# Gated causal convolution layer followed by a routed expert feed-forward network

A Trainium2 kernel in raw Bass, and a series of changes to it. Each change is traced through the code, then its result is given.

The kernel walks over G groups of 128 rows in `stages`: the first four and the last two are unrolled, the rest run in a `Fori` of pairs, and many buffers have two slots indexed by `u`. In each stage PE convolves with `strip` into `y_bank`, DVE multiplies and computes the scale and bias of each normalisation, GpSimd adds head terms, ACT evacuates PSUM, normalises and writes the normalised rows with `xn2_out`, and SP moves data. Routing then gives every row a place, GpSimd scatters the rows from `xn_rows` into `sorted_x`, and tiles of 128 sorted rows pass through the gate, up and down matrices of their expert. Each float32 operand of the convolution and expert matmuls is split into a high and a low part. All ordering between engines is by hand-counted semaphores such as `s_xnc`, `s_scat`, `s_xtr`, `s_xT` and `s_hid`.

## The inputs

The reference program's inputs, by name, type and shape:

~~~text
x: float32 [8, 256, 512]
fside_S2_0: float32 [256]
ctx_2048: float32 [8, 256, 512]
g_xattn: float32 [1]
g_ffn: float32 [1]
L0_xattn_k: float32 [32, 512]
L0_ffn_router_w: float32 [512, 8]
L0_ffn_gate_w: float32 [8, 512, 1024]
L0_ffn_up_w: float32 [8, 512, 1024]
L0_ffn_down_w: float32 [8, 1024, 512]
~~~

## The kernel

This version passes the check below. Parts that the changes do not touch are left out, as marked.

~~~python
import concourse.bass as bass
from concourse import mybir
from contextlib import ExitStack
def flamingo_layer_kernel(
    nc: bass.Bass,
    x_rows: bass.AP,
    x_back: bass.AP,
    ctx_cols: bass.AP,
    ctx_back: bass.AP,
    skip: bass.AP,
    g_xattn: bass.AP,
    g_ffn: bass.AP,
    k: bass.AP,
    router_w: bass.AP,
    gate_w: bass.AP,
    up_w: bass.AP,
    down_w: bass.AP,
    out: bass.AP,
):
    f32 = mybir.dt.float32
    f32r = mybir.dt.float32r
    i32 = mybir.dt.int32
    bf16 = mybir.dt.bfloat16
    ALU = mybir.AluOpType
    ACT = mybir.ActivationFunctionType
    AX = mybir.AxisListType.X
    P = 128
    G, _, L = x_rows.shape
    H = k.shape[0]
    J = 8
    NB = P // (2 * J)
    LB = L // P
    COL = NB * J * J
    E, _, I = gate_w.shape
    IB = I // P
    TILES = G + E + 1
    G1 = G - 2
    SPARE = 2
    GS = G - 6
    SPACE = G1 + E + SPARE * E
    FILL = 3
    EPS = 1e-5
    ROWS = G * P
    NOBODY = 2 * ROWS
    KPAD = P + L
    ROW = L + 16
    CH = 4
    CW = LB * I // CH
    MW = CH * CW
    kparts = nc.dram_tensor("kparts", [H, 2, KPAD], f32)
    x2_dram = nc.dram_tensor("x2_dram", [G, P, L], f32)
    sorted_x = nc.dram_tensor("sorted_x", [FILL * (G - 2) * P, ROW], f32)
# ... lines 53 to 199 left out
    with ctx:
        def sem(name):
            return ctx.enter_context(nc.semaphore(name))
        psum = [ctx.enter_context(nc.psum_tensor(f"bank{n}", [P, 512], f32)) for n in range(4)]
        pairs = [ctx.enter_context(nc.psum_tensor(f"pair{n}", [P, 1024], f32)) for n in range(2)]
# ... lines 205 to 280 left out
        def wait(eng, s, value):
            if isinstance(value, int) and value <= 0:
                return
            eng.wait_ge(s, value)
        def stages(eng, body):
            for g in range(4):
                body(g, g % 2, g // 2)
            with eng.Fori(2, G // 2 - 1) as pair:
                body(2 * pair, 0, pair)
                body(2 * pair + 1, 1, pair)
            body(G - 2, 0, G // 2 - 1)
            body(G - 1, 1, G // 2 - 1)
        def blk(g, size=1):
            if isinstance(g, int):
                return slice(g * size, (g + 1) * size)
            return bass.ds(g * size, size)
        def known(g, test):
            return test(g) if isinstance(g, int) else True
        s_ready = [sem(f"s_ready_{n}") for n in ("gate", "up", "down")]
# ... lines 300 to 305 left out
        def raw_chunk(kind, c):
            return raw[:, c, :] if kind < 2 else raw[:, c, :].rearrange("p (k n) -> p k n", k=2)
        GATE, UP, DOWN = range(3)
        ROUTE_STEPS = (4, 20, 24, 28, 41)
        def step(dve, n, instruction):
            instruction.then_inc(s_route, 1)
            dve.wait_ge(s_route, n)
        def pick_experts(dve, part, a, b):
            n = 0 if part == 0 else ROUTE_STEPS[1]
            V = nc.vector
# ... lines 316 to 325 left out
        def count_first(pe):
            pe.wait_ge(s_kv, 2 * G)
            pe.wait_ge(s_hot, 1)
            nc.tensor.matmul(v_bank[:, 0:(G1 + 1) * E], upper_b[:, :],
                             hot[:, 0:G1 + 1, :].rearrange("p g e -> p (g e)"), start=True, stop=False)
            for g in range(G1):
                nc.tensor.matmul(v_bank[:, (g + 1) * E:(G1 + 1) * E], ones_b[:, :],
                                        hot[:, g, :].unsqueeze(1).broadcast_to([P, G1 - g, E]),
                                        start=False, stop=False)
            for g in range(GS):
                last = nc.tensor.matmul(taken_bank, ones_b[:, :], hot[:, g, :], start=False, stop=(g == GS - 1))
            last.then_inc(s_cnt, 1)
# ... lines 338 to 346 left out
        def places_first(dve):
            n = ROUTE_STEPS[0]
            V = nc.vector
# ... lines 350 to 372 left out
        def choose(dve, groups):
            for g in groups:
                nc.vector.tensor_scalar(chosen[:, g, :], count_up[:, :], pos_f[:, g:g + 1], None, ALU.is_equal)\
                    .then_inc(s_choice, 1)
        def places_last(dve):
            n = ROUTE_STEPS[2]
            V = nc.vector
# ... lines 380 to 390 left out
        def tile_table(dve):
            n = ROUTE_STEPS[3]
            V = nc.vector
# ... lines 394 to 417 left out
            V.tensor_copy(tile_q[:, :], tq_f[0:1, 0:TILES]).then_inc(s_tab, 1)
        def scatter(eng, groups):
            for g in groups:
                nc.gpsimd.indirect_dma_start(
                    out=sorted_x[:, :], out_offset=bass.IndirectOffsetOnAxis(ap=pos[:, g:g + 1], axis=0),
                    in_=xn_rows[:, g * (L + 1):g * (L + 1) + ROW], in_offset=None).then_inc(s_scat, 16)
        def load_matrix(eng, kind, e, before=None, q_before=0):
            for c in range(CH):
                if before is not None:
                    eng.wait_ge(s_ready[before], q_before * CH + (c + 1))
                eng.dma_start(raw_chunk(kind, c), weight_chunk(kind, e, c)).then_inc(s_wraw[c], 16)
        def slot_parts(kind, slot, c):
# ... lines 430 to 434 left out
        def first_raw(kind, c):
            return raw[:, c, :] if kind == GATE else up_raw[c][:, :]
        def first_high_parts(act, kind, chunks):
            for c in chunks:
                act.wait_ge(s_wraw[c] if kind == GATE else s_wup[c], 16)
                nc.scalar.activation(slot_parts(kind, 0, c)[0], first_raw(kind, c), ACT.Copy).then_inc(s_whi, 1)
        def first_low_parts(dve, kind, chunks):
            for c in chunks:
                hi, lo = slot_parts(kind, 0, c)
                dve.wait_ge(s_whi, kind * CH + c + 1)
                nc.vector.tensor_tensor(lo, first_raw(kind, c), hi.bitcast(f32), ALU.subtract)\
                    .then_inc(s_ready[kind], 1)
# ... lines 447 to 480 left out
        FIRST = 5
# ... lines 482 to 490 left out
        def half_of(t, n):
            return t[:, n * (LB // 2):(n + 1) * (LB // 2), :].rearrange("p b t -> p (b t)")
        def flat(t):
            return t[:, :, :].rearrange("p b t -> p (b t)")
        with nc.Block() as block:
            @block.sync
            def _(eng):
                def rows(dram, g):
                    return dram[blk(g), :, :].rearrange("o p n -> (o p) n")
                def load_x(g, u, n):
                    wait(eng, s_xn, g - 1)
                    eng.dma_start(x_in[:, u, :], rows(x_back, g)).then_inc(s_x[u], 16)
                def load_cK(g, u):
                    wait(eng, s_kv, 2 * (g - 1))
                    eng.dma_start(cK[:, u, :], rows(ctx_back, g)).then_inc(s_cK[u], 16)
                def load_cT(g, u):
                    wait(eng, s_p, (g - 1) * 2 * LB)
                    wait(eng, s_skp, g - 1)
                    eng.dma_start(cT[:, u, :], rows(ctx_cols, g)).then_inc(s_c[u], 16)
                def load_t(g, u):
                    wait(eng, s_y, g * 2 * LB - 2 * LB)
                    back = bass.AP(kparts, 4 * g * KPAD + 1, [[1, P], [KPAD, 4], [1, L]])
                    eng.dma_start(strip[u][:, :, :].bitcast(f32), back).then_inc(s_t[u], 16)
                def load_t_first():
                    for hh, done in enumerate((s_tfirst, s_t[0])):
                        back = bass.AP(kparts, 2 * hh * KPAD + 1, [[1, P], [KPAD, 2], [1, L]])
                        eng.dma_start(strip[0][:, 2 * hh:2 * hh + 2, :].bitcast(f32), back).then_inc(done, 16)
                def store_x2(g, u):
                    eng.wait_ge(s_x2, g + 1)
                    eng.dma_start(rows(x2_dram, g), x_res[:, u, :]).then_inc(s_x2st[u], 16)
                def fill_rows(g):
                    eng.dma_start(sorted_x[blk(g - 1, FILL * P), :].rearrange("(k p) n -> p k n", p=P),
                                  fill[:, :].unsqueeze(1).broadcast_to([P, FILL, ROW])).then_inc(s_zfill, 16)
                def stage(g, u, n):
                    if known(g, lambda g: g < G - 2):
# ... lines 526 to 571 left out
                load_matrix(eng, UP, 1, GATE, 1)
                def load_three(q, before, q_before):
                    load_matrix(eng, GATE, q + 2, before, q_before)
                    load_matrix(eng, UP, q + 2, GATE, q + 2)
                    load_matrix(eng, DOWN, q + 1, UP, q + 2)
# ... lines 577 to 583 left out
            def _(eng):
                nc.gpsimd.memset(fill[:, 0:L], 0.0).then_inc(s_const, 1)
                nc.gpsimd.memset(fill[:, L:ROW], float(NOBODY)).then_inc(s_const, 1)
                nc.gpsimd.memset(ident[:, :], 0.0).then_inc(s_const, 1)
                nc.gpsimd.memset(ones[:, :], 1.0).then_inc(s_const, 1)
                nc.gpsimd.memset(ones_b[:, :], 1.0).then_inc(s_const, 1)
                eng.wait_ge(s_const, 5)
# ... lines 591 to 629 left out
                def second_low():
                    some = slice(LB * COL // 2, LB * COL)
                    eng.wait_ge(s_khi, 2)
                    nc.gpsimd.tensor_tensor(kv_lo[0][:, 1, some], kv[:, 1, some],
                                            kv_hi[0][:, 1, some].bitcast(f32), ALU.subtract).then_inc(s_klo, 1)
                def skip_last(g, u, n):
                    eng.wait_ge(s_skc, g + 1)
                    eng.wait_ge(s_c[u], 16 * (n + 1))
                    wait(eng, s_att, g - 1)
                    nc.gpsimd.tensor_tensor(
                        prod[u][:, J, :].rearrange("p (a h j) -> p a h j", h=2, j=J),
                        cT[:, u, :].rearrange("p (a h j) -> p a h j", h=2, j=J),
                        skip_w[:, u, :, :].unsqueeze(3).broadcast_to([P, LB * NB, 2, J]), ALU.mult)\
                        .then_inc(s_skp, 1)
                def add_pairs(g, u):
                    eng.wait_ge(s_p, (g + 1) * 2 * LB)
                    nc.gpsimd.tensor_tensor(prod[u][:, 0:J // 2, :], prod[u][:, 0:J // 2, :],
                                            prod[u][:, J // 2:J, :], ALU.add).then_inc(s_add, 1)
                def add_half_pairs(g, u, hh):
                    eng.wait_ge(s_p, g * 2 * LB + (hh + 1) * LB)
                    terms = prod[u][:, 0:J, :].rearrange("p i (a r) -> p i a r", r=2 * J)[:, :, :, hh * J:(hh + 1) * J]
                    nc.gpsimd.tensor_tensor(terms[:, 0:J // 2], terms[:, 0:J // 2], terms[:, J // 2:J], ALU.add)\
                        .then_inc(s_add, 1)
                def before_conv(g, u):
                    for hh in range(2):
                        if isinstance(g, int) and g == 0 and hh == 0:
                            eng.wait_ge(s_small, 32)
                            eng.wait_ge(s_klo, 1)
                        skip_first(g, u, hh)
                        if isinstance(g, int) and g == 0:
                            if hh == 1:
                                second_low()
                        else:
                            kv_low(g, u, hh)
                        if isinstance(g, int) and g == 1 and hh == 0:
                            add_half_pairs(0, 0, 0)
                def stage(g, u, n):
                    if isinstance(g, int) and g == 1:
                        add_half_pairs(0, 0, 1)
                    elif known(g, lambda g: g >= 2):
                        add_pairs(g - 1, 1 - u)
                    if known(g, lambda g: g >= 1):
                        skip_last(g - 1, 1 - u, n - 1 + u)
                    if known(g, lambda g: g < G - 1):
                        before_conv(g + 1, 1 - u)
                before_conv(0, 0)
                stages(eng, stage)
                skip_last(G - 1, 1, G // 2 - 1)
                add_half_pairs(G - 1, 1, 0)
                eng.wait_ge(s_pos, 1)
                eng.wait_ge(s_xnc, G1 + 1)
                eng.wait_ge(s_zfill, 16 * (G - 2))
                scatter(eng, range(G1))
                eng.wait_ge(s_pos, 2)
                eng.wait_ge(s_xnc, G)
                scatter(eng, range(G1, G))
                one = ones[:, 0:1]
                def after(place, *waits):
                    for s, value in waits:
                        wait(eng, s, value)
                    nc.gpsimd.tensor_tensor(mark_pool[:, place:place + 1], one, one, ALU.mult)
                def low_x(t):
                    eng.wait_ge(s_xT, t + 1)
                    if not isinstance(t, int):
                        nc.gpsimd.tensor_tensor(flat(xT_lo), xT_raw[:, :], flat(xT_hi).bitcast(f32),
                                                ALU.subtract).then_inc(s_xlo, 1)
                    wait(eng, s_held, t)
                    nc.gpsimd.tensor_tensor(id_next[:, :], xs[:, L:L + 1], one, ALU.mult).then_inc(s_next, 1)
                def out_rows(t):
                    eng.wait_ge(s_ys, t + 1)
                    eng.wait_ge(s_x2s, 16 * (t + 1))
# ... lines 701 to 706 left out
                def tile(t):
                    eng.wait_ge(s_next, t + 1)
                    nc.gpsimd.tensor_tensor(id_held[:, :], id_next[:, :], one, ALU.mult).then_inc(s_held, 1)
                    if not isinstance(t, int):
                        eng.wait_ge(s_silu, t + 1)
                        eng.wait_ge(s_upc, t + 1)
                        nc.gpsimd.tensor_tensor(hid[:, :], hid[:, :], mid[:, :], ALU.mult).then_inc(s_hid, 1)
                    low_x(t + 1)
                    if known(t, lambda t: t > 0):
                        out_rows(t - 1)
                    eng.wait_ge(s_hT, t + 1)
                    nc.gpsimd.tensor_tensor(flat(hT_lo), mid[:, :], flat(hT_hi).bitcast(f32), ALU.subtract)\
                        .then_inc(s_hlo, 1)
                    after(0, (s_held, t + 1), (s_out, 16 * t))
                    nc.gpsimd.tensor_copy(id_rows[:, :], id_held[:, :]).then_inc(s_ids, 1)
                    after(2, (s_ids, t + 1))
                    nc.gpsimd.indirect_dma_start(
                        out=x2s[:, :], out_offset=None, in_=x2_dram[:, :, :].rearrange("g p n -> (g p) n"),
                        in_offset=bass.IndirectOffsetOnAxis(ap=id_rows[:, 0:1], axis=0),
                        bounds_check=ROWS - 1, oob_is_err=False).then_inc(s_x2s, 16)
# ... lines 727 to 733 left out
                last, prior = tiles(eng, tile)
                after(0, (s_next, last + 1), (s_ready[DOWN], E * CH))
                nc.gpsimd.tensor_copy(id_end[:, :], id_next[:, :]).then_inc(s_id_end, 1)
                nc.gpsimd.memset(x2s_end[:, :], 0.0).then_inc(s_id_end, 1)
# ... lines 738 to 751 left out
            def _(act):
                def root1(g):
                    act.wait_ge(s_var1, g + 1)
                    nc.scalar.activation(sd1[:, :], ve1[:, :], ACT.Sqrt).then_inc(s_sd1, 1)
                def norm(dst, src, rs, nb, done):
                    nc.scalar.activation(dst, src, ACT.Identity, bias=nb[:, 0:1], scale=rs[:, 0:1]).then_inc(done, 1)
                def norm1(g, u):
                    act.wait_ge(s_nb1, g + 1)
                    wait(act, s_vtr, g)
                    norm(xn[:, :], x_in[:, u, :], rs1, nb1, s_xn)
                def norm2(g, u):
                    act.wait_ge(s_nb2, g + 1)
                    wait(act, s_x2tr, g - 1)
                    wait(act, s_xnc, g - 1)
                    norm(xn2[:, u, :], x_res[:, u, :], rs2, nb2, s_xn2)
                def xn2_out(g, u):
                    act.wait_ge(s_xn2, g + 1)
                    nc.scalar.activation(xn_all[:, blk(g), 0:L].rearrange("p o n -> p (o n)"), xn2[:, u, :],
                                         ACT.Copy).then_inc(s_xnc, 1)
                def k_high():
                    act.wait_ge(s_kin, 16)
                    nc.scalar.activation(k_hi[:, :], k_raw[:, :], ACT.Copy).then_inc(s_khalf, 1)
                def kv_high(g, u, hh):
                    h = 2 * g + hh
                    act.wait_ge(s_kv, h + 1)
                    wait(act, s_y, (h - 3) * LB)
                    nc.scalar.activation(kv_hi[u][:, hh, :], kv[:, hh, :], ACT.Copy).then_inc(s_khi, 1)
                def logits_out(g):
                    act.wait_ge(s_log, g + 1)
# ... lines 781 to 784 left out
                def skip_out(g, u):
                    act.wait_ge(s_skf, g + 1)
                    wait(act, s_skp, g - 1)
                    nc.scalar.activation(skip_w[:, u, :, :].rearrange("p a h -> p (a h)"), skip_bank, ACT.Copy)\
                        .then_inc(s_skc, 1)
                def root2(g):
                    act.wait_ge(s_var2, g + 1)
                    nc.scalar.activation(sd2[:, :], ve2[:, :], ACT.Sqrt).then_inc(s_sd2, 1)
# ... lines 793 to 830 left out
                for hh in range(2):
                    for n, (outer, done) in enumerate(((s_kv0, s_khi0), (s_kv, s_khi))):
                        some = slice(n * LB * COL // 2, (n + 1) * LB * COL // 2)
                        act.wait_ge(outer, hh + 1)
                        nc.scalar.activation(kv_hi[0][:, hh, some], kv[:, hh, some], ACT.Copy).then_inc(done, 1)
                act.wait_ge(s_gates, 32)
                nc.scalar.activation(tanh_x[:, :], tanh_x[:, :], ACT.Tanh).then_inc(s_tanh, 1)
# ... lines 838 to 841 left out
                act.wait_ge(s_y, G * 2 * LB)
                first_high_parts(act, UP, range(CH))
                root2(G - 1)
                norm2(G - 1, 1)
                xn2T_out(G - 1)
                xn2_out(G - 1, 1)
                logits_out(G - 1)
                nc.scalar.activation(mark_act[:, :], ones[:, 0:1], ACT.Silu)
                for n, (turned, done) in enumerate(((s_xtr0, s_xT0), (s_xtr, s_xT))):
                    act.wait_ge(turned, 1)
                    nc.scalar.activation(half_of(xT_hi_first, n), picked[n][:, 0:L // 2], ACT.Copy)\
                        .then_inc(done, 1)
                def load(t):
                    if not isinstance(t, int) or t > 1:
                        act.wait_ge(s_next, t)
                    at = at_one[0:1, 0:1] if isinstance(t, int) and t == 1 else tile_at[0:1, blk(t)]
                    place = bass.ds(act.value_load(at, min_val=0,
                                                   max_val=(FILL * (G - 2) - 1) * P), P)
                    act.dma_start(xs[:, :], sorted_x[place, 0:L + 1]).then_inc(s_xs, 16)
                def x_parts(t):
                    act.wait_ge(s_xtr, t + 1)
                    nc.scalar.activation(flat(xT_hi), x_bank[:, :], ACT.Copy)
                    wait(act, s_xlo, t)
                    nc.scalar.activation(xT_raw[:, :], x_bank[:, :], ACT.Copy).then_inc(s_xT, 1)
                def out_tile(t):
                    act.wait_ge(s_down, t + 1)
                    wait(act, s_out, 16 * t)
                    nc.scalar.activation(ys[:, :], out_bank[:, :], ACT.Copy, scale=tanh_f[:, 0:1]).then_inc(s_ys, 1)
                def tile(t):
                    if not isinstance(t, int):
                        act.wait_ge(s_gate, t + 1)
                        nc.scalar.activation(hid[:, :], gate_bank[:, :], ACT.Silu).then_inc(s_silu, 1)
                    if isinstance(t, int):
                        act.wait_ge(s_xtr, 2)
                        nc.scalar.activation(flat(xT_hi), x_bank[:, :], ACT.Copy).then_inc(s_xT, 1)
                        act.wait_ge(s_hid, 1)
                        nc.scalar.activation(mark_act[:, :], ones[:, 0:1], ACT.Copy).then_inc(s_upc, 1)
                    else:
                        act.wait_ge(s_up, t + 1)
                        wait(act, s_hlo, t)
                        nc.scalar.activation(mid[:, :], up_bank[:, :], ACT.Copy).then_inc(s_upc, 1)
                        x_parts(t + 1)
                    if known(t, lambda t: t > 0):
                        out_tile(t - 1)
                    load(t + 2)
                    act.wait_ge(s_htr, t + 1)
                    act.wait_ge(s_hid, t + 1)
                    for n in range(2):
                        nc.scalar.activation(hT_hi[:, n * LB:(n + 1) * LB, :].rearrange("p b t -> p (b t)"),
                                             h_bank[n][:, :], ACT.Copy)
                    for n in range(2):
                        last = nc.scalar.activation(mid[:, n * 512:(n + 1) * 512], h_bank[n][:, :], ACT.Copy)
                    last.then_inc(s_hT, 1)
                act.wait_ge(s_gate, 1)
                nc.scalar.activation(hid[:, :], gate_bank[:, :], ACT.Silu).then_inc(s_silu, 1)
                act.wait_ge(s_scat, 16 * G)
                act.wait_ge(s_one, 1)
                load(1)
                act.dma_start(id_first[:, :], sorted_x[0:P, L:ROW]).then_inc(s_id_first, 16)
                last, prior = tiles(act, tile)
                act.wait_ge(s_gate, last + 1)
                nc.scalar.activation(hid[:, :], gate_bank[:, :], ACT.Silu).then_inc(s_silu, 1)
                act.wait_ge(s_htr, last + 1)
                for n in range(2):
                    nc.scalar.activation(hT_hi_end[:, n * LB:(n + 1) * LB, :].rearrange("p b t -> p (b t)"),
                                         h_bank[n][:, :], ACT.Copy).then_inc(s_hi_end, 1)
                act.wait_ge(s_xs, 16 * last + 16)
                out_tile(prior)
            @block.vector
            def _(dve):
# ... lines 912 to 925 left out
                def ln1(g, u, n):
                    dve.wait_ge(s_x[u], 16 * (n + 1))
                    norm_first(x_in[:, u, :], mv1, ve1, s_var1, s_ln1, g)
                    norm_last(mv1, sd1, rs1, nb1, s_sd1, s_xn, s_nb1, s_ln1, g)
                def k_low():
                    dve.wait_ge(s_khalf, 1)
                    nc.vector.tensor_tensor(k_lo[:, :], k_raw[:, :], k_hi[:, :].bitcast(f32), ALU.subtract)\
                        .then_inc(s_kpart, 1)
# ... lines 934 to 986 left out
                def ln2_first(g, u):
                    dve.wait_ge(s_x2, g + 1)
                    norm_first(x_res[:, u, :], mv2, ve2, s_var2, s_ln2, g)
                def ln2_last(g):
                    norm_last(mv2, sd2, rs2, nb2, s_sd2, s_xn2, s_nb2, s_ln2, g)
# ... lines 992 to 997 left out
                def add_fours(g, u):
                    dve.wait_ge(s_add, G + 2 if isinstance(g, int) and g == G - 1 else g + 2)
                    nc.vector.tensor_tensor(prod[u][:, 0:2, :], prod[u][:, 0:2, :], prod[u][:, 2:4, :], ALU.add)\
                        .then_inc(s_add2, 1)
# ... lines 1002 to 1007 left out
                def stage(g, u, n):
# ... lines 1009 to 1037 left out
                    if final:
                        places_first(dve)
                    if before:
                        ln2_first(g - 1, 1 - u)
                        ln2_last(g - 1)
                    if not second:
                        product(g, u, n, 1, 1)
                    if final:
# ... lines 1046 to 1066 left out
                choose(dve, range(7, GS))
                first_low_parts(dve, GATE, range(1, CH - 1))
                pick_experts(dve, 1, G1, G)
                first_low_parts(dve, GATE, range(CH - 1, CH))
                for n, (high, done) in enumerate(((s_xT0, s_xlo0), (s_xT, s_xlo))):
                    dve.wait_ge(high, 1)
                    nc.vector.tensor_tensor(half_of(xT_lo_first, n), picked[n][:, 0:L // 2],
                                            half_of(xT_hi_first, n).bitcast(f32), ALU.subtract).then_inc(done, 1)
                places_last(dve)
                first_low_parts(dve, UP, range(CH))
                tile_table(dve)
                def split_matrix(kind, slot, count, chunks=range(CH)):
                    for c in chunks:
                        hi, lo = slot_parts(kind, slot, c)
                        dve.wait_ge(s_wraw[c], count * 16)
                        nc.vector.tensor_copy(hi, raw[:, c, :]).then_inc(s_whi, 1)
                        dve.wait_ge(s_whi, count * CH + (c + 1))
                        nc.vector.tensor_tensor(lo, raw[:, c, :], hi.bitcast(f32), ALU.subtract)\
                            .then_inc(s_ready[kind], 1)
                dve.wait_ge(s_att, G)
                dve.wait_ge(s_xtr, 1)
                split_matrix(DOWN, 0, 2, range(1))
                dve.wait_ge(s_silu, 1)
                dve.wait_ge(s_up, 1)
                nc.vector.tensor_tensor(hid[:, :], hid[:, :], up_bank[:, :], ALU.mult).then_inc(s_hid, 1)
                dve.wait_ge(s_xT, 2)
                nc.vector.tensor_tensor(flat(xT_lo), x_bank[:, :], flat(xT_hi).bitcast(f32), ALU.subtract)\
                    .then_inc(s_xlo, 1)
                split_matrix(DOWN, 0, 2, range(1, CH))
                for u in range(2):
                    dve.wait_ge(s_x2st[u], 16 * (G // 2))
                dve.wait_ge(s_log, G)
                split_matrix(GATE, 1, 3)
                dve.wait_ge(s_scat, 16 * G)
                split_matrix(UP, 1, 4)
                with dve.Fori(0, E // 2 - 1) as pair:
                    for u in range(2):
                        q = 2 * pair + u
                        end = dve.value_load(end_q[0:1, blk(q)], min_val=1, max_val=TILES)
                        dve.wait_ge(s_gate, end)
                        split_matrix(GATE, u, 3 * q + FIRST)
                        dve.wait_ge(s_up, end)
                        split_matrix(UP, u, 3 * q + (FIRST + 1))
                        dve.wait_ge(s_down, end)
                        split_matrix(DOWN, 0, 3 * q + (FIRST + 2))
                end = dve.value_load(end_q[0:1, E - 2:E - 1], min_val=1, max_val=TILES)
                dve.wait_ge(s_down, end)
                split_matrix(DOWN, 0, 3 * E - 1)
                last = dve.value_load(n_used[0:1, 1:2], min_val=G - 1, max_val=TILES - 1)
                dve.wait_ge(s_silu, last + 1)
                dve.wait_ge(s_up, last + 1)
                nc.vector.tensor_tensor(hid[:, :], hid[:, :], up_bank[:, :], ALU.mult).then_inc(s_hid_end, 1)
                for n in range(2):
                    dve.wait_ge(s_hi_end, n + 1)
# ... lines 1121 to 1129 left out
            def _(pe):
                def transposes(bank, src, done):
# ... lines 1132 to 1134 left out
                    last.then_inc(done, 1)
                def keep_busy(n):
                    for _ in range(n):
                        nc.tensor.transpose(y_bank[3][:, 0:P], ident[:, :], ident[:, :])
                def v_in(g):
                    pe.wait_ge(s_xn, g + 1)
                    wait(pe, s_kv, 2 * g)
                    transposes(v_bank, lambda cols: xn[:, cols], s_vtr)
                def conv(g, u, n, hh, blocks):
                    h = 2 * g + hh
                    for lb in blocks:
                        halves = isinstance(g, int) and g == 0
                        if lb == 0:
                            pe.wait_ge(s_klo0 if halves else s_klo, h + 1)
                            if halves and hh == 0:
                                pe.wait_ge(s_tfirst, 16)
                            elif hh == 0 or halves:
                                pe.wait_ge(s_t[u], 16 * (n + 1))
                        if halves and lb == LB // 2:
                            pe.wait_ge(s_klo, h + 1)
                        wait(pe, s_p, (h - 1) * LB + lb + 1)
                        for mb in range(lb + 1):
                            d = lb - mb
                            for n, (t, v) in enumerate(((0, kv_hi), (0, kv_lo), (1, kv_hi))):
                                last = nc.tensor.matmul(
                                    y_bank[lb][:, :], strip[u][:, 2 * hh + t, d * P:(d + 1) * P],
                                    v[u][:, hh, mb * COL:(mb + 1) * COL],
                                    start=(mb == 0 and n == 0), stop=(mb == lb and n == 2))
                        last.then_inc(s_y, 1)
                def logits_of(g):
                    pe.wait_ge(s_xn2T, g + 1)
                    wait(pe, s_logc, g)
                    pe.wait_ge(s_skc, min(g + 2, G) if isinstance(g, int) else g + 2)
                    for b in range(LB):
                        last = nc.tensor.matmul(log_bank, xn2T[:, b, :], router[:, b, :],
                                                start=(b == 0), stop=(b == LB - 1))
                    last.then_inc(s_log, 1)
                def skip_turn(g, u):
                    pe.wait_ge(s_skw, g + 1)
                    wait(pe, s_skc, g)
                    nc.tensor.matmul(skip_bank, flip[:, :], skip_r[:, u, :, :].rearrange("p a h -> p (a h)"),
                                     start=True, stop=True).then_inc(s_skf, 1)
                def sum_heads(g, u):
                    five = isinstance(g, int) and g in (0, G - 1)
                    if five:
                        pe.wait_ge(s_add, 2 if g == 0 else G + 2)
                    else:
                        pe.wait_ge(s_add2, g)
                    pe.wait_ge(s_skp, g + 1)
                    wait(pe, s_x2, g)
                    terms = [0, 1, 2, 3, J] if five else [0, 1, J]
                    for lb in range(LB):
                        for i in terms:
                            last = nc.tensor.matmul(att_bank[:, lb * P:(lb + 1) * P],
                                                    prod[u][:, i, lb * P:(lb + 1) * P], ident[:, :],
                                                    start=(i == 0), stop=(i == J), is_transpose=True)
                    last.then_inc(s_att, 1)
                def x2_in(g, u):
                    pe.wait_ge(s_xn2, g + 1)
                    wait(pe, s_xn2T, g)
                    transposes(x2T_bank, lambda cols: xn2[:, u, cols], s_x2tr)
                def stage(g, u, n):
                    before = known(g, lambda g: g >= 1)
                    conv(g, u, n, 0, (0, 1, 2))
                    if isinstance(g, int) and g == 0:
                        v_in(1)
                    if known(g, lambda g: g >= 2):
                        logits_of(g - 2)
                    first = isinstance(g, int) and g == 0
                    second = isinstance(g, int) and g == 1
                    if not first:
                        skip_turn(g, u)
                    conv(g, u, n, 0, (3,))
                    if first:
                        skip_turn(g, u)
                    if before and not second:
                        sum_heads(g - 1, 1 - u)
                    conv(g, u, n, 1, (0,))
                    if isinstance(g, int) and g == G - 1:
                        count_first(pe)
                    conv(g, u, n, 1, (1,))
                    if second:
                        sum_heads(0, 0)
                    conv(g, u, n, 1, (2, 3))
                    if known(g, lambda g: g < G - 2):
                        v_in(g + 2)
                    if before:
                        x2_in(g - 1, 1 - u)
                pe.wait_ge(s_const, 9)
                keep_busy(18)
                v_in(0)
                keep_busy(26)
                stages(pe, stage)
                def expert_of(t):
                    return pe.value_load(tile_q[0:1, blk(t)], min_val=0, max_val=E - 1)
                def x_in_array(t):
                    pe.wait_ge(s_xs, 16 * t)
                    wait(pe, s_xT, t)
                    for b in range(LB):
                        last = nc.tensor.transpose(x_bank[:, b * P:(b + 1) * P], xs[:, b * P:(b + 1) * P],
                                                   ident[:, :])
                    last.then_inc(s_xtr, 1)
                def take(groups, blocks=range(LB), done=None):
                    for g in groups:
                        pe.wait_ge(s_choice, g + 1)
                        for b in blocks:
                            n, c = divmod(b, LB // 2)
                            last = nc.tensor.matmul(picked[n][:, c * P:(c + 1) * P], xn_all[:, g, b * P:(b + 1) * P],
                                                    chosen[:, g, :], start=(g == 0 and c == 0),
                                                    stop=(g == GS - 1 and c == LB // 2 - 1))
                    if done is not None:
                        last.then_inc(done, 1)
                def project_half(bank, weights, slot, x, half, first=None):
                    x_hi, x_lo = x
                    for b in range(LB):
                        hi = slot * (2 * MW) + (b * I + half * 512)
                        lo = slot * (2 * MW) + (MW + b * I + half * 512)
                        if first is not None:
                            pe.wait_ge(s_ready[first], b + 1)
                        if first == GATE and b == LB // 2:
                            pe.wait_ge(s_xlo, 1)
                        for n, (a, o) in enumerate(((x_hi, hi), (x_hi, lo), (x_lo, hi))):
                            last = nc.tensor.matmul(bank[:, half * 512:(half + 1) * 512], a[:, b, :],
                                                    weights[:, bass.ds(o, 512)],
                                                    start=(b == 0 and n == 0), stop=(b == LB - 1 and n == 2))
                    return last
                def project(bank, weights, slot, done):
                    for half in range(I // 512):
                        last = project_half(bank, weights, slot, (xT_hi, xT_lo), half)
                    last.then_inc(done, 1)
                x_first = (xT_hi_first, xT_lo_first)
                def down_part(bank, hi, lo, blocks):
                    for b in blocks:
                        for n, (a, w) in enumerate(((hi, down_hi), (hi, down_lo), (lo, down_hi))):
                            last = nc.tensor.matmul(bank[:, :], a[:, b, :], w[:, b * 512:(b + 1) * 512],
                                                    start=(b == 0 and n == 0), stop=(b == IB - 1 and n == 2))
                    return last
                def down(t):
                    q = expert_of(t)
                    pe.wait_ge(s_hlo, t + 1)
                    wait(pe, s_ys, t)
                    for c in range(CH):
                        pe.wait_ge(s_ready[DOWN], q * CH + (c + 1))
                        last = down_part(out_bank, hT_hi, hT_lo, (2 * c, 2 * c + 1))
                    last.then_inc(s_down, 1)
                def turn_hid():
                    for b in range(IB):
                        last = nc.tensor.transpose(h_bank[b // LB][:, (b % LB) * P:(b % LB + 1) * P],
                                                   hid[:, b * P:(b + 1) * P], ident[:, :])
                    last.then_inc(s_htr, 1)
                def front_of_first():
                    pe.wait_ge(s_xlo0, 1)
                    pe.wait_ge(s_x2, G)
                    project_half(gate_bank, gate, 0, x_first, 0, GATE)
                    project_half(gate_bank, gate, 0, x_first, 1).then_inc(s_gate, 1)
                    pe.wait_ge(s_logc, G)
                    project_half(up_bank, up, 0, x_first, 0, UP)
                    project_half(up_bank, up, 0, x_first, 1).then_inc(s_up, 1)
                    x_in_array(1)
                def tile(t):
                    if isinstance(t, int):
                        pe.wait_ge(s_hid, 1)
                        turn_hid()
                        return
                    q = expert_of(t)
                    slot = q % 2
                    pe.wait_ge(s_xlo, t + 1)
                    wait(pe, s_silu, t)
                    pe.wait_ge(s_ready[GATE], (q + 1) * CH)
                    project(gate_bank, gate, slot, s_gate)
                    wait(pe, s_upc, t)
                    pe.wait_ge(s_ready[UP], (q + 1) * CH)
                    project(up_bank, up, slot, s_up)
                    x_in_array(t + 1)
                    down(t - 1)
                    pe.wait_ge(s_hid, t + 1)
                    pe.wait_ge(s_hT, t)
                    turn_hid()
                pe.wait_ge(s_xnc, GS)
                pe.wait_ge(s_p, (2 * G - 1) * LB + 2)
                take(range(2))
                logits_of(G - 2)
                take(range(2, 3))
                sum_heads(G - 1, 1)
                take(range(3, 7))
                x2_in(G - 1, 1)
                take(range(7, 8))
                logits_of(G - 1)
                take(range(8, GS - 1))
                take(range(GS - 1, GS), range(LB // 2), s_xtr0)
                count_last(pe)
                take(range(GS - 1, GS), range(LB // 2, LB), s_xtr)
                keep_busy(3)
                front_of_first()
                end, prior = tiles(pe, tile)
                slot = (E - 1) % 2
                pe.wait_ge(s_xlo, end + 1)
                pe.wait_ge(s_silu, end)
                pe.wait_ge(s_ready[GATE], E * CH)
                project(gate_bank, gate, slot, s_gate)
                pe.wait_ge(s_upc, end)
                pe.wait_ge(s_ready[UP], E * CH)
                project(up_bank, up, slot, s_up)
                pe.wait_ge(s_hlo, end)
                pe.wait_ge(s_ys, prior)
                pe.wait_ge(s_ready[DOWN], E * CH)
                down_part(out_bank, hT_hi, hT_lo, range(2))
                pe.wait_ge(s_hid_end, 1)
# ... lines 1343 to 1350 left out
_NAMES = {
# ... lines 1352 to 1355 left out
def kernel(**inputs):
# ... lines 1357 to 1362 left out
    def by_group(a):
        a = np.asarray(a).reshape(nb, groups, 16, length).transpose(1, 0, 2, 3)
        return a.reshape(groups, nb * 16, length)
    arrays = {n: np.asarray(inputs[m]) for n, m in _NAMES.items()}
    arrays["x_rows"] = by_group(inputs["x"])
# ... lines 1368 to 1374 left out
    for name, a in arrays.items():
        arrays[name] = a = np.ascontiguousarray(a)
        args.append(nc.dram_tensor(name, a.shape, mb.dt.from_np(a.dtype), kind="ExternalInput").ap())
    args.append(nc.dram_tensor("out", arrays["x_rows"].shape, mb.dt.float32, kind="ExternalOutput").ap())
# ... lines 1379 to 1382 left out
~~~

## The check

Each version is built for the chip and then run in the instruction-level simulator with its race detector on. The run must end, and the outputs must be finite and agree with the reference within bounds. A version can fail by a data race (a PSUM bank conflict among them), a semaphore race, a deadlock, NaN or inf, wrong values, a read of memory that it has not written, or a refusal by the build. The simulator fills memory that was never written with NaN and refuses most reads of bytes that still belong to an earlier tile.

## Change 1, to the kernel above

~~~diff
--- before.py
+++ after.py
@@ -677,9 +677,11 @@
                 skip_last(G - 1, 1, G // 2 - 1)
                 add_half_pairs(G - 1, 1, 0)
                 eng.wait_ge(s_pos, 1)
+                eng.wait_ge(s_xnc, G1)
+                eng.wait_ge(s_zfill, 16 * (G - 2))
+                scatter(eng, range(G1 - 1))
                 eng.wait_ge(s_xnc, G1 + 1)
-                eng.wait_ge(s_zfill, 16 * (G - 2))
-                scatter(eng, range(G1))
+                scatter(eng, range(G1 - 1, G1))
                 eng.wait_ge(s_pos, 2)
                 eng.wait_ge(s_xnc, G)
                 scatter(eng, range(G1, G))
@@ -872,18 +874,21 @@
                         act.wait_ge(s_gate, t + 1)
                         nc.scalar.activation(hid[:, :], gate_bank[:, :], ACT.Silu).then_inc(s_silu, 1)
                     if isinstance(t, int):
+                        act.wait_ge(s_hid, 1)
+                        nc.scalar.activation(mark_act[:, :], ones[:, 0:1], ACT.Copy).then_inc(s_upc, 1)
+                        hid_parts(t)
                         act.wait_ge(s_xtr, 2)
                         nc.scalar.activation(flat(xT_hi), x_bank[:, :], ACT.Copy).then_inc(s_xT, 1)
-                        act.wait_ge(s_hid, 1)
-                        nc.scalar.activation(mark_act[:, :], ones[:, 0:1], ACT.Copy).then_inc(s_upc, 1)
-                    else:
-                        act.wait_ge(s_up, t + 1)
-                        wait(act, s_hlo, t)
-                        nc.scalar.activation(mid[:, :], up_bank[:, :], ACT.Copy).then_inc(s_upc, 1)
-                        x_parts(t + 1)
-                    if known(t, lambda t: t > 0):
-                        out_tile(t - 1)
+                        load(2)
+                        return
+                    act.wait_ge(s_up, t + 1)
+                    wait(act, s_hlo, t)
+                    nc.scalar.activation(mid[:, :], up_bank[:, :], ACT.Copy).then_inc(s_upc, 1)
+                    x_parts(t + 1)
+                    out_tile(t - 1)
                     load(t + 2)
+                    hid_parts(t)
+                def hid_parts(t):
                     act.wait_ge(s_htr, t + 1)
                     act.wait_ge(s_hid, t + 1)
                     for n in range(2):
@@ -1089,10 +1094,11 @@
                 dve.wait_ge(s_silu, 1)
                 dve.wait_ge(s_up, 1)
                 nc.vector.tensor_tensor(hid[:, :], hid[:, :], up_bank[:, :], ALU.mult).then_inc(s_hid, 1)
+                split_matrix(DOWN, 0, 2, range(1, CH - 1))
                 dve.wait_ge(s_xT, 2)
                 nc.vector.tensor_tensor(flat(xT_lo), x_bank[:, :], flat(xT_hi).bitcast(f32), ALU.subtract)\
                     .then_inc(s_xlo, 1)
-                split_matrix(DOWN, 0, 2, range(1, CH))
+                split_matrix(DOWN, 0, 2, range(CH - 1, CH))
                 for u in range(2):
                     dve.wait_ge(s_x2st[u], 16 * (G // 2))
                 dve.wait_ge(s_log, G)
@@ -1221,9 +1227,8 @@
                     if before:
                         x2_in(g - 1, 1 - u)
                 pe.wait_ge(s_const, 9)
-                keep_busy(18)
                 v_in(0)
-                keep_busy(26)
+                keep_busy(14)
                 stages(pe, stage)
                 def expert_of(t):
                     return pe.value_load(tile_q[0:1, blk(t)], min_val=0, max_val=E - 1)
@@ -1310,11 +1315,10 @@
                     pe.wait_ge(s_hid, t + 1)
                     pe.wait_ge(s_hT, t)
                     turn_hid()
+                logits_of(G - 2)
                 pe.wait_ge(s_xnc, GS)
                 pe.wait_ge(s_p, (2 * G - 1) * LB + 2)
-                take(range(2))
-                logits_of(G - 2)
-                take(range(2, 3))
+                take(range(3))
                 sum_heads(G - 1, 1)
                 take(range(3, 7))
                 x2_in(G - 1, 1)
~~~

The change splits the first scatters by `s_xnc`, puts `hid_parts` before the `xT_hi` copy in ACT's first tile, moves part of the DOWN split before DVE's `s_xT` wait, trims `keep_busy` and hoists `logits_of(G - 2)`. Two things are to be checked: whether each early scatter's `xn_rows` window is complete at `s_xnc` of `G1`, and whether the first tile's reordered waits form no cycle.

`scatter` reads `xn_rows[:, g * (L + 1):g * (L + 1) + ROW]` with `ROW = L + 16`, so group g's window is row g plus 15 elements of row g + 1. The highest early group, G1 - 2, ends inside row G1 - 1. `xn2_out` adds one to `s_xnc` per group, in group order, so G1 means rows 0 to G1 - 1 are written. Later calls write rows G1 and above, outside every early window. Group G1 - 1 still waits for `G1 + 1`.

In ACT's tile 0, `hid_parts` needs `s_hid` and `s_htr` of 1. DVE raises `s_hid` before `dve.wait_ge(s_xT, 2)`; the DOWN chunks moved ahead of that wait still stand behind the `s_att` and `s_xtr` waits that guard chunk 0, and their split needs only `s_wraw` and `s_whi`. PE raises `s_htr` after `x_in_array(1)`, which needs `s_xT` of 1 and the `s_xs` of `load(1)`, and makes `s_xtr` 2. ACT then makes `s_xT` 2, `low_x(1)` makes `s_next` 2, and `load(2)` proceeds. The waits run one way.

`take(range(3))` raises no semaphore, so nothing `logits_of(G - 2)` awaits depends on it. The trimmed `keep_busy` calls only fill `y_bank[3]` ahead of `conv`.

Verdict: it passes the check.

Result: the version passed the check.

## Change 2, to the kernel above

~~~diff
--- before.py
+++ after.py
@@ -677,7 +677,7 @@
                 skip_last(G - 1, 1, G // 2 - 1)
                 add_half_pairs(G - 1, 1, 0)
                 eng.wait_ge(s_pos, 1)
-                eng.wait_ge(s_xnc, G1 + 1)
+                eng.wait_ge(s_xnc, G1)
                 eng.wait_ge(s_zfill, 16 * (G - 2))
                 scatter(eng, range(G1))
                 eng.wait_ge(s_pos, 2)
~~~

The change lowers the `s_xnc` wait before `scatter(eng, range(G1))` from `G1 + 1` to `G1`. Two things are to be checked: whether all `ROW` elements of `xn_rows` that the scatter of group `G1 - 1` reads are written by the time `s_xnc` is `G1`, and whether `s_pos` of 1 covers the `pos` columns of all `G1` groups.

For group g, `scatter` reads `xn_rows[:, g * (L + 1):g * (L + 1) + ROW]`. Rows lie L + 1 elements apart and `ROW = L + 16`, so the slice runs 15 elements into row g + 1. For g = G1 - 1 these are the first 15 elements of row G1, which `xn2_out` writes for group G1 through `xn_all[:, blk(g), 0:L]`. Each `xn2_out` adds one to `s_xnc`, in group order. A count of G1 therefore covers rows 0 to G1 - 1, and row G1 is increment G1 + 1.

On the other side, `xn2_out` waits only for `s_xn2`; ACT's `act.wait_ge(s_scat, 16 * G)` stands after the last group's write. So the DMA's read of row G1 and ACT's write to it have no order in either direction.

The `s_pos` wait and the `range(G1)` behind it are untouched. `load` fetches `sorted_x[place, 0:L + 1]`, so the 15 elements are padding to the tile loads, but the read and the write of the same `xn_rows` bytes are a data race.

Verdict: it fails with a data race.

Result: the version failed with a data race.

~~~text
RaceCondition: Single-core race (core 0)
WRITE(xn_rows_109) without proper synchronization with prior op READ(xn_rows_109) that updates s_scat to 224, but this WRITE only waited on s_scat >= 0. The prior op is SDMA packets on SWDGE queue 0 (qPoolDynamic) engines 0,1,2,3,4,5,6,7,8,9,10,11,12,13,14,15 (#13 on engine 0).
Prior Instruction I-825 :  PL DMACopy out=[dt.float32@sorted_x_set:[[528, 5376], [1, 528]]] in=[dt.float32@xn_rows_109_set+6669:[[8223, 128], [1, 528]], dt.int32@pos_60_set+13:[[16, 128], [1, 1]], R[Pool_last_index_823]] queue=qPoolDynamic mode=Copy oob_is_err=True cce_op=AluOpType.bypass single_packet=False ant_dge_precooked=False  update:S[s_scat]+=16
[cut]
~~~

## Change 3, on top of change 1

~~~diff
--- before.py
+++ after.py
@@ -1227,8 +1227,9 @@
                     if before:
                         x2_in(g - 1, 1 - u)
                 pe.wait_ge(s_const, 9)
+                keep_busy(18)
                 v_in(0)
-                keep_busy(14)
+                keep_busy(26)
                 stages(pe, stage)
                 def expert_of(t):
                     return pe.value_load(tile_q[0:1, blk(t)], min_val=0, max_val=E - 1)
@@ -1295,11 +1296,11 @@
                     pe.wait_ge(s_logc, G)
                     project_half(up_bank, up, 0, x_first, 0, UP)
                     project_half(up_bank, up, 0, x_first, 1).then_inc(s_up, 1)
-                    x_in_array(1)
                 def tile(t):
                     if isinstance(t, int):
                         pe.wait_ge(s_hid, 1)
                         turn_hid()
+                        x_in_array(1)
                         return
                     q = expert_of(t)
                     slot = q % 2
@@ -1315,10 +1316,11 @@
                     pe.wait_ge(s_hid, t + 1)
                     pe.wait_ge(s_hT, t)
                     turn_hid()
-                logits_of(G - 2)
                 pe.wait_ge(s_xnc, GS)
                 pe.wait_ge(s_p, (2 * G - 1) * LB + 2)
-                take(range(3))
+                take(range(2))
+                logits_of(G - 2)
+                take(range(2, 3))
                 sum_heads(G - 1, 1)
                 take(range(3, 7))
                 x2_in(G - 1, 1)
~~~

The change restores the longer `keep_busy` runs, moves `x_in_array(1)` from `front_of_first` to after the first tile's `turn_hid`, and puts `logits_of(G - 2)` back between `take` calls. Two things are to be checked: whether `s_hid` and `s_htr` reach 1 without needing `s_xtr` of 2, and whether the `start=True` write to `log_bank` leaves the open sums in `picked` intact.

DVE raises `s_hid` to 1 after `s_att` of G, `s_xtr` of 1, one DOWN chunk, `s_silu` of 1 and `s_up` of 1. The last `take` gives `s_xtr` its first count; `s_gate`, which ACT's Silu awaits, and `s_up` come from `front_of_first`. PE's tile 0 then waits for `s_hid` alone, and `turn_hid` makes `s_htr` 1. `x_in_array(1)` follows with `s_xT` of 1 and the `s_xs` of `load(1)`, which ACT issues before its tiles. ACT asks for `s_xtr` of 2 only after `hid_parts`, and DVE for `s_xT` of 2 only after `s_hid`, so no wait points back.

`take` sets `start=True` only at g == 0 and c == 0; afterwards `picked` lives on its has_written bits. The Trainium skill's PSUM page limits that flag's clearing to the bank written. The version it starts from already runs `logits_of(G - 1)` between `take(range(7, 8))` and `take(range(8, GS - 1))`, over open sums, so `log_bank` is a separate bank.

The two restored `keep_busy` calls write `y_bank[3]` before `conv` overwrites it; the TensorE page has matmuls complete in program order.

Verdict: it passes the check.

Result: the version passed the check.

## Change 4, to the kernel above

~~~diff
--- before.py
+++ after.py
@@ -677,9 +677,11 @@
                 skip_last(G - 1, 1, G // 2 - 1)
                 add_half_pairs(G - 1, 1, 0)
                 eng.wait_ge(s_pos, 1)
+                eng.wait_ge(s_xnc, G1)
+                eng.wait_ge(s_zfill, 16 * (G - 2))
+                scatter(eng, range(G1 - 1))
                 eng.wait_ge(s_xnc, G1 + 1)
-                eng.wait_ge(s_zfill, 16 * (G - 2))
-                scatter(eng, range(G1))
+                scatter(eng, range(G1 - 1, G1))
                 eng.wait_ge(s_pos, 2)
                 eng.wait_ge(s_xnc, G)
                 scatter(eng, range(G1, G))
~~~

The change issues the scatters of the first `G1 - 1` groups once `s_xnc` is `G1` and leaves group `G1 - 1` waiting for `G1 + 1`. Two things are to be checked: whether the `ROW` elements of `xn_rows` read for group `G1 - 2` are all written at `s_xnc` of `G1`, and whether the `s_zfill` wait still precedes every scatter into `sorted_x`.

`scatter` reads `ROW = L + 16` elements from offset `g * (L + 1)`, so group g takes row g and the first 15 elements of row g + 1. The early call is `range(G1 - 1)`, whose highest group, G1 - 2, ends inside row G1 - 1. `xn2_out` raises `s_xnc` once per group on completion, in group order, so G1 means row G1 - 1 is written. The `xn2_out` calls still to come write rows G1 and above, which no early window touches. Group G1 - 1, whose window enters row G1, stands behind `eng.wait_ge(s_xnc, G1 + 1)`.

`sorted_x` has `FILL * (G - 2) * P` rows and each `fill_rows` covers `FILL * P` of them and adds 16. The wait for `16 * (G - 2)` asks for every increment of all G - 2 fills; the Trainium skill's DMA page says only the full count means landed data. It still stands before the first scatter, and GpSimd reaches the other scatters after it.

The scatters number (G1 - 1) + 1 + 2 = G, so ACT's `s_scat` wait for `16 * G` is met.

Verdict: it passes the check.

Result: the version passed the check.
